# A change to a kernel

A Trainium2 kernel in Tile. Each change is traced through the code before it is run; then its result is given, and at the end why.

## The inputs

From the reference program:

~~~python
kernel_name = 'mk_hybrid_d1_jaxref_r4_ed8cb4'
~~~

The reference program's inputs, by name, type and shape:

~~~text
L0_attn_a_u: float32 [2, 2048, 256]
L0_attn_a_W_in: float32 [1288, 256]
L0_attn_a_conv_w: float32 [768, 4]
L0_attn_a_conv_b: float32 [768]
L0_attn_a_dt_bias: float32 [8]
L0_attn_a_A_log: float32 [8]
L0_attn_a_D: float32 [8]
L0_attn_a_norm_w: float32 [512]
L0_attn_a_W_out: float32 [256, 512]
L0_attn_b_w_qkv: float32 [3072, 256]
L0_attn_b_w_out: float32 [256, 1024]
L0_attn_b_ln_w: float32 [256]
L0_attn_b_ln_b: float32 [256]
L0_ffn_Wr: float32 [8, 256]
L0_ffn_br: float32 [8]
L0_ffn_Wl1: float32 [8, 256, 1024]
L0_ffn_bl1: float32 [8, 1024]
L0_ffn_Wl2: float32 [8, 512, 256]
L0_ffn_bl2: float32 [8, 256]
L0_ffn_biases_N: float32 [8]
~~~

## The kernel

This version passes the check below. Parts that the changes do not touch are left out, as marked.

~~~python
from contextlib import ExitStack
import concourse.bass as bass
import concourse.tile as tile
from concourse import mybir
from concourse.masks import make_identity
from concourse._compat import with_exitstack
F32 = mybir.dt.float32
AF = mybir.ActivationFunctionType
ALU = mybir.AluOpType
AX = mybir.AxisListType
P = 128
DM = 256
KD = DM // P
NB, L = 2, 2048
GT = 4
TG = GT * P
NS = L // TG
EPS = 1e-5
DI = 512
NH, HD = 8, 64
DS = 128
NC = (DI + 2 * DS) // P
KC = 4
AH, AD = 16, 64
AW = AH * AD
NA = AW // P
NE, FH = 8, 512
NHT = FH // P
NT = NB * L
TT = 2 * P
NPT = 2 * NT // TT
NHF = NE - 1
NTT = NPT + NHF
# ... lines 34 to 59 left out
):
    nc = tc.nc
    const = ctx.enter_context(tc.tile_pool(name="const", bufs=1))
    xpool = ctx.enter_context(tc.tile_pool(name="x", bufs=1))
    rt1 = ctx.enter_context(tc.tile_pool(name="rt1", bufs=1))
    rt2 = ctx.enter_context(tc.tile_pool(name="rt2", bufs=2))
    fe = ctx.enter_context(tc.tile_pool(name="fe", bufs=2))
    ctx.enter_context(tc.manual_schedule(engines={mybir.EngineType.SP}))
    lnp = ctx.enter_context(tc.tile_pool(name="ln", bufs=2))
    ps = ctx.enter_context(tc.tile_pool(name="ps", bufs=2, space=bass.MemoryType.PSUM))
    def bank(tag, name):
        return ps.tile([P, 512], F32, tag=tag, name=name)
    order = [(b, s) for s in range(NS) for b in range(NB)]
    xg = {}
    def flat(ap):
        return ap.rearrange("b l d -> (b l) d")
    def x_rows(ap, b, s):
        r = b * L + s * TG
        return ap[r : r + TG, :].rearrange("(t p) d -> p t d", p=P)
    def o_rows(ap, b, s):
        r = order.index((b, s)) * TG
        return ap[r : r + TG, :].rearrange("(t p) d -> p t d", p=P)
    def load_x(b, s, rows):
        xg[b, s] = xpool.tile([P, GT, DM], F32, tag=f"x{(s * NB + b) % 4}", name=f"x{b}{s}")
        nc.sync.dma_start(xg[b, s], rows)
    ident = const.tile([P, P], F32, name="ident")
    make_identity(nc, ident)
    ones = const.tile([P, P], F32, name="ones")
    nc.gpsimd.memset(ones, 1.0)
    tri = const.tile([P, P], F32, name="tri")
# ... lines 90 to 92 left out
    low = const.tile([P, P], F32, name="low")
# ... lines 94 to 96 left out
    mid = const.tile([P, P], F32, name="mid")
    nc.vector.tensor_scalar(mid, tri, tri[:, P // 2 - 1 : P // 2], None, ALU.subtract)
    pair = const.tile([P, P], F32, name="pair")
    nc.gpsimd.memset(pair, 0.0)
    nc.gpsimd.memset(pair[0:AD, 0:AD], 1.0)
    nc.gpsimd.memset(pair[AD:P, AD:P], 1.0)
    before = const.tile([P, NE, NE], F32, name="before")
# ... lines 104 to 112 left out
    mhalf = const.tile([P, GT], F32, name="mhalf")
    nc.gpsimd.memset(mhalf, -0.5)
    load_x(*order[0], x_rows(flat(u), *order[0]))
    ssm_w = tc.tile_pool(name="ssm_w", bufs=1)
    ssm_wp = ssm_w.__enter__()
    w_in_sb = ssm_wp.tile([P, KD, w_in.shape[1]], F32, name="w_in_sb")
    nc.sync.dma_start(w_in_sb, w_in.rearrange("(k p) e -> p k e", p=P))
    def load_const(name, shape, src):
        t = const.tile(shape, F32, name=name)
        nc.sync.dma_start(t, src)
        return t
    conv_w_sb = load_const("conv_w_sb", [P, NC, KC], conv_w)
    conv_b_sb = load_const("conv_b_sb", [P, NC], conv_b)
# ... lines 126 to 131 left out
    w_out_sb = ssm_wp.tile([P, DI // P, DM], F32, name="w_out_sb")
# ... lines 133 to 138 left out
    def count(name, shape, pattern, base=0, mult=0):
        t = const.tile(shape, F32, name=name)
        nc.gpsimd.iota(t, pattern, base=base, channel_multiplier=mult, allow_small_or_imprecise_dtypes=True)
        return t
    region = count("region", [P, NE], [[NT, NE]], base=-1)
    token = const.tile([P, NT // P], I32, name="token")
    nc.gpsimd.iota(token, [[P, NT // P]], base=0, channel_multiplier=1)
# ... lines 146 to 150 left out
    lane = fe.tile([P, nr], I32, tag="xT", name="lane")
    nc.gpsimd.iota(lane, [[1, nr]], base=0, channel_multiplier=nr)
    nc.vector.tensor_scalar(lane, lane, TT - 1, None, ALU.bitwise_and)
    empty = fe.tile([P, nr, 2], F32, tag="gT", name="empty", bufs=1)
# ... lines 155 to 157 left out
    zero = fe.tile([P, 2, DM], F32, tag="y", name="zero")
    nc.gpsimd.memset(zero, 0.0)
    class Aside:
        def __init__(self):
            self.waiting = []
        def add(self, steps):
            self.waiting.append(steps)
        def step(self, n=1):
            while n and self.waiting:
                try:
                    next(self.waiting[0])
                    n -= 1
                except StopIteration:
                    self.waiting.pop(0)
        def rest(self):
            while self.waiting:
                self.step()
    aside = Aside()
    def layernorm(x, name):
        st = lnp.tile([P, GT, 6], F32, tag="st", name=f"st_{name}")
        mv = lnp.tile([P, GT, 2], F32, tag="mv", name=f"mv_{name}")
        for t in range(GT):
            nc.vector.bn_stats(st[:, t, :], x[:, t, :])
            nc.vector.bn_aggr(mv[:, t, :], st[:, t, :])
        yield
        rs = lnp.tile([P, GT], F32, tag="rs", name=f"rs_{name}")
        nc.vector.tensor_scalar(rs, mv[:, :, 1], EPS, None, ALU.add)
        nc.gpsimd.tensor_tensor(rs, rs, mhalf, ALU.pow)
        yield
        xn = lnp.tile([P, GT, DM], F32, tag="xn", name=f"xn_{name}")
        for t in range(GT):
            nc.vector.tensor_scalar(
                xn[:, t, :], x[:, t, :], mv[:, t, 0:1], rs[:, t : t + 1], ALU.subtract, ALU.mult
            )
        return xn
    def transpose_group(dst, xn, name, scale=None, bias=None):
        for k in range(KD):
            pt = bank("T", f"pt_{name}_{k}")
            for t in range(GT):
                nc.tensor.transpose(pt[:, t * P : (t + 1) * P], xn[:, t, k * P : (k + 1) * P], ident)
            if scale is None:
                nc.scalar.copy(dst[:, k, :], pt)
            else:
                nc.scalar.activation(
                    dst[:, k, :], pt, AF.Identity, bias=bias[:, k : k + 1], scale=scale[:, k : k + 1]
                )
    def apart(i, group, reason):
        tc.declare_no_dep(i.ins, group=group, reason=reason)
        tc.add_to_no_dep_group(group, i.ins)
    class Experts:
        def __init__(self, name, acc):
# ... lines 209 to 215 left out
            self.off = rt2.tile([P, NE], F32, tag=f"off{name}", name=f"off0_{name}")
            nc.gpsimd.tensor_copy(self.off, region)
            self.pay = const.tile([P, NT // P, 2, 2], F32, name=f"pay_{name}")
            nc.gpsimd.tensor_copy(
                self.pay[:, :, :, 0].bitcast(I32), token.unsqueeze(2).to_broadcast([P, NT // P, 2])
            )
            self.taken = rt2.tile([P, NE], F32, tag=f"taken{name}", name=f"taken_{name}")
            nc.gpsimd.memset(self.taken, 0.0)
        def prepare(self, b, s, tag):
            name = self.name
            nm = f"{name}{b}{s}"
            x = xg[b, s]
            nc.sync.dma_start(o_rows(self.acc, b, s), x)
            xn = yield from layernorm(x, nm)
            nc.sync.dma_start(o_rows(self.xnd, b, s), xn)
            yield
            xT = rt2.tile([P, KD, TG], F32, tag="rxT", name=f"rxT_{nm}", bufs=1)
            transpose_group(xT, xn, nm)
            pr = bank(tag, f"pr_{nm}")
            for t in range(GT):
                for k in range(KD):
# ... lines 237 to 242 left out
                    )
            yield
            gn, gnn = [P, GT, NE], [P, GT, NE, NE]
            sc = rt2.tile(gn, F32, tag="sc", name=f"sc_{nm}")
# ... lines 247 to 252 left out
            se = rt2.tile(gn, F32, tag="se", name=f"se_{nm}")
            nc.vector.tensor_tensor(se, sc, bias_sb.unsqueeze(1).to_broadcast(gn), ALU.add)
            gt = rt2.tile(gnn, F32, tag="gt", name=f"gt_{nm}")
            eq = rt2.tile(gnn, F32, tag="eq", name=f"eq_{nm}", bufs=1)
# ... lines 257 to 262 left out
            sel = rt2.tile(gn, F32, tag="sel", name=f"sel_{nm}")
            nc.vector.tensor_reduce(sel, gt, AX.X, ALU.add)
            nc.vector.tensor_scalar(sel, sel, 1.5, None, ALU.is_lt)
            yield
            pk = bank(tag, f"pk_{nm}")
            n = GT * NE
# ... lines 269 to 271 left out
            offs = rt2.tile(gn, F32, tag="offs", name=f"offs_{nm}")
            nc.vector.tensor_copy(offs[:, 0, :], self.off)
            for t in range(GT):
                if t + 1 < GT:
                    to = offs[:, t + 1, :]
                else:
                    self.off = to = rt2.tile([P, NE], F32, tag=f"off{name}", name=f"off_{nm}")
                nc.vector.tensor_tensor(to, offs[:, t, :], pk[:, n + t * NE : n + (t + 1) * NE], ALU.add)
            slot = rt2.tile(gn, F32, tag="slot", name=f"slot_{nm}")
            nc.vector.tensor_tensor(slot, offs, pk[:, 0:n].rearrange("p (t n) -> p t n", t=GT), ALU.add)
            nc.vector.tensor_tensor(slot, slot, sel, ALU.mult)
            hi = rt2.tile([P, GT], F32, tag="hi", name=f"hi_{nm}")
            lo = rt2.tile([P, GT], F32, tag="lo", name=f"lo_{nm}")
            nc.vector.tensor_reduce(hi, slot, AX.X, ALU.max)
            nc.vector.tensor_reduce(lo, slot, AX.X, ALU.add)
            at = rt2.tile([P, GT, 2], I32, tag="at", name=f"at_{nm}")
            nc.vector.tensor_tensor(at[:, :, 0], lo, hi, ALU.subtract)
            nc.vector.tensor_copy(at[:, :, 1], hi)
            yield
            mx = rt2.tile([P, GT], F32, tag="mx", name=f"mx_{nm}")
            nc.vector.tensor_reduce(mx, sc, AX.X, ALU.max)
            nc.vector.tensor_tensor(sc, sc, mx.unsqueeze(2).to_broadcast(gn), ALU.subtract)
            nc.scalar.activation(sc, sc, AF.Exp)
            w = rt2.tile(gn, F32, tag="w", name=f"w_{nm}")
            nc.vector.tensor_tensor(w, sel, sc, ALU.mult)
            nc.vector.tensor_reduce(mx, w, AX.X, ALU.add)
            nc.vector.reciprocal(mx, mx)
            nc.vector.tensor_tensor(w, w, mx.unsqueeze(2).to_broadcast(gn), ALU.mult)
            g0 = order.index((b, s)) * GT
            pay = self.pay[:, g0 : g0 + GT]
            nc.vector.tensor_tensor(slot, slot, hi.unsqueeze(2).to_broadcast(gn), ALU.is_equal)
            nc.vector.tensor_tensor(slot, slot, w, ALU.mult)
            nc.vector.tensor_reduce(pay[:, :, 1, 1], slot, AX.X, ALU.add)
            nc.vector.tensor_tensor(w, w, slot, ALU.subtract)
            nc.vector.tensor_reduce(pay[:, :, 0, 1], w, AX.X, ALU.add)
            self.slots = pay, at
        def enter(self):
            pay, at = self.slots
            for t in range(GT):
                for c in range(2):
                    i = nc.gpsimd.indirect_dma_start(
                        out=self.table,
                        out_offset=bass.IndirectOffsetOnAxis(ap=at[:, t, c : c + 1], axis=0),
                        in_=pay[:, t, c, :],
                        in_offset=None,
                    )
                    apart(i, f"table_{self.name}", "slots differ")
                    tc.declare_no_dep(i.ins, group=f"rows_{self.name}", reason="slots of full tiles are taken")
                yield
        def plan_early(self, groups, last):
            m = last - len(self.seq)
            full = (2 * groups * TG - NE * (TT - 1) + TT - 1) // TT
            assert last <= full and 0 < m <= 16
            name = f"{self.name}e{last}"
            def small(tag, shape):
                return rt1.tile([P, *shape], F32, tag=f"{tag}e", name=f"{tag}_{name}")
            cnt = small("cnt", [NE])
            nc.vector.tensor_tensor(cnt, self.off, region, ALU.subtract)
            nf = NT // TT - 1
            over = small("over", [NE, nf])
            nc.vector.tensor_tensor(
                over,
                cnt.unsqueeze(2).to_broadcast([P, NE, nf]),
                fulls.unsqueeze(1).to_broadcast([P, NE, nf]),
                ALU.is_gt,
            )
            left = small("left", [NE])
            nc.vector.tensor_reduce(left, over, AX.X, ALU.add)
            nc.vector.tensor_tensor(left, left, self.taken, ALU.subtract)
            cm = small("cm", [NE, NE])
            nc.vector.tensor_tensor(cm, before, left.unsqueeze(1).to_broadcast([P, NE, NE]), ALU.mult)
            ahead = small("ahead", [NE])
            nc.vector.tensor_reduce(ahead, cm, AX.X, ALU.add)
            cum = small("cum", [NE])
            nc.vector.tensor_tensor(cum, ahead, left, ALU.add)
            tn = [P, m, NE]
            past = small("past", [16, NE])[:, :m, :]
            nc.vector.tensor_tensor(
                past,
                nth[:, :m].unsqueeze(2).to_broadcast(tn),
                cum.unsqueeze(1).to_broadcast(tn),
                ALU.is_ge,
            )
            e = small("e", [16])[:, :m]
            nc.vector.tensor_reduce(e, past, AX.X, ALU.add)
            nc.vector.tensor_tensor(
                past, e.unsqueeze(2).to_broadcast(tn), expert.unsqueeze(1).to_broadcast(tn), ALU.is_equal
            )
            off = small("off", [NE])
            nc.vector.tensor_tensor(off, self.taken, ahead, ALU.subtract)
            nc.vector.tensor_tensor(past, past, off.unsqueeze(1).to_broadcast(tn), ALU.mult)
            row = small("row", [16])[:, :m]
            nc.vector.tensor_reduce(row, past, AX.X, ALU.add)
            nc.vector.tensor_tensor(row, row, nth[:, :m], ALU.add)
            nc.vector.tensor_scalar(row, row, float(TT), None, ALU.mult)
            nc.vector.scalar_tensor_tensor(row, e, float(NT), row, ALU.mult, ALU.add)
            plan_i = rt2.tile([P, 2, 16], I32, tag="plane", name=f"plan_{name}")
            nc.vector.tensor_copy(plan_i[:, 0, :m], e)
            nc.vector.tensor_copy(plan_i[:, 1, :m], row)
            nc.vector.tensor_scalar(ahead, ahead, -1.0, float(m), ALU.mult, ALU.add)
            nc.vector.tensor_scalar(ahead, ahead, 0.0, None, ALU.max)
            nc.vector.tensor_tensor(ahead, ahead, left, ALU.min)
            taken = rt2.tile([P, NE], F32, tag=f"taken{self.name}", name=f"taken_{name}")
            nc.vector.tensor_tensor(taken, self.taken, ahead, ALU.add)
            self.taken = taken
            self.seq += [(f"{self.name}e{len(self.seq) + i}", 2, plan_i, i, groups * TG) for i in range(m)]
            self.fetch(self.next[1] + 2, 0)
        def plan(self):
            name = self.name
            NPT = 2 * NT // TT - len(self.seq)
            NTT = NPT + NHF
            cnt = rt1.tile([P, NE], F32, tag="cnt", name=f"cnt_{name}")
            nc.vector.tensor_tensor(cnt, self.off, region, ALU.subtract)
            nk = NT // P
            over = rt1.tile([P, NE, nk], F32, tag="over", name=f"over_{name}")
            nc.vector.tensor_tensor(
                over,
                cnt.unsqueeze(2).to_broadcast([P, NE, nk]),
                steps.unsqueeze(1).to_broadcast([P, NE, nk]),
                ALU.is_gt,
            )
            def small(tag, shape):
                return rt1.tile([P, *shape], F32, tag=tag, name=f"{tag}_{name}")
            halves, two, odd = small("halves", [NE]), small("two", [NE]), small("odd", [NE])
            nc.vector.tensor_reduce(halves, over, AX.X, ALU.add)
            nc.vector.tensor_reduce(two, over[:, :, 1::2], AX.X, ALU.add)
            nc.vector.scalar_tensor_tensor(odd, two, -2.0, halves, ALU.mult, ALU.add)
            left = small("left", [NE])
            nc.vector.tensor_tensor(left, two, self.taken, ALU.subtract)
            def sums(tag, of):
                cm = small(f"cm{tag}", [NE, NE])
                nc.vector.tensor_tensor(cm, before, of.unsqueeze(1).to_broadcast([P, NE, NE]), ALU.mult)
                cum = small(f"cum{tag}", [NE])
                nc.vector.tensor_reduce(cum, cm, AX.X, ALU.add)
                nc.vector.tensor_tensor(cum, cum, of, ALU.add)
                return cum
            cp, co = sums("p", left), sums("o", odd)
            np_, no = cp[:, NE - 1 :], co[:, NE - 1 :]
            fro = small("fro", [NTT])
            nc.vector.tensor_scalar(fro[:, :NPT], nth[:, :NPT], np_, None, ALU.subtract)
            free = small("free", [1])
            nc.vector.tensor_scalar(free, np_, -1.0, float(NPT), ALU.mult, ALU.add)
            nc.vector.tensor_scalar(free, free, 0.0, None, ALU.max)
            nc.vector.tensor_scalar(fro[:, NPT:], nth[:, :NHF], free, None, ALU.add)
            late = small("late", [NHF])
            nc.vector.tensor_scalar(late, fro[:, NPT:], no, None, ALU.subtract)
            paired = small("paired", [NTT])
            nc.vector.tensor_scalar(paired[:, :NPT], fro[:, :NPT], 0.0, None, ALU.is_lt)
            nc.vector.tensor_scalar(paired[:, NPT:], late, 0.0, None, ALU.is_ge)
            at2 = small("at2", [NHF, NHF // 2])
            twos = steps[:, 1 : 1 + NHF // 2]
            nc.vector.scalar_tensor_tensor(
                at2,
                late.unsqueeze(2).to_broadcast([P, NHF, NHF // 2]),
                float(P // 2),
                twos.unsqueeze(1).to_broadcast([P, NHF, NHF // 2]),
                ALU.mult,
                ALU.is_ge,
            )
            d2 = small("d2", [NHF])
            nc.vector.tensor_reduce(d2, at2, AX.X, ALU.add)
            q = small("q", [NTT])
            nc.vector.tensor_copy(q[:, :NPT], nth[:, :NPT])
            nc.vector.tensor_scalar(q[:, NPT:], d2, float(NPT), None, ALU.add)
            half = small("half", [NTT])
            nc.vector.memset(half, 0.0)
            nc.vector.scalar_tensor_tensor(half[:, NPT:], d2, -2.0, late, ALU.mult, ALU.add)
            tn = [P, NTT, NE]
            def place(tag, at, cum, of):
                past = small("past", [NTT, NE])
                nc.vector.tensor_tensor(
                    past, at.unsqueeze(2).to_broadcast(tn), cum.unsqueeze(1).to_broadcast(tn), ALU.is_ge
                )
                e = small(f"e{tag}", [NTT])
                nc.vector.tensor_reduce(e, past, AX.X, ALU.add)
                nc.vector.tensor_tensor(past, past, of.unsqueeze(1).to_broadcast(tn), ALU.mult)
                n = small(f"n{tag}", [NTT])
                nc.vector.tensor_reduce(n, past, AX.X, ALU.add)
                return e, n, past
            ep, npast, past = place("p", q, cp, left)
            rowp = small("rowp", [NTT])
            nc.vector.tensor_tensor(
                past, ep.unsqueeze(2).to_broadcast(tn), expert.unsqueeze(1).to_broadcast(tn), ALU.is_equal
            )
            nc.vector.tensor_tensor(past, past, self.taken.unsqueeze(1).to_broadcast(tn), ALU.mult)
            nc.vector.tensor_reduce(rowp, past, AX.X, ALU.add)
            nc.vector.tensor_tensor(rowp, rowp, npast, ALU.subtract)
            nc.vector.tensor_tensor(rowp, rowp, q, ALU.add)
            nc.vector.scalar_tensor_tensor(rowp, rowp, 2.0, half, ALU.mult, ALU.add)
            eo, _, past = place("o", fro, co, odd)
            nc.vector.tensor_tensor(
                past, eo.unsqueeze(2).to_broadcast(tn), expert.unsqueeze(1).to_broadcast(tn), ALU.is_equal
            )
            nc.vector.tensor_tensor(past, past, two.unsqueeze(1).to_broadcast(tn), ALU.mult)
            rowo = small("rowo", [NTT])
            nc.vector.tensor_reduce(rowo, past, AX.X, ALU.add)
            nc.vector.tensor_scalar(rowo, rowo, 2.0, None, ALU.mult)
            for a, b in ((ep, eo), (rowp, rowo)):
                nc.vector.tensor_tensor(a, a, b, ALU.subtract)
                nc.vector.tensor_tensor(a, a, paired, ALU.mult)
                nc.vector.tensor_tensor(a, a, b, ALU.add)
            nc.vector.tensor_scalar(rowp, rowp, float(P), None, ALU.mult)
            nc.vector.scalar_tensor_tensor(rowp, ep, float(NT), rowp, ALU.mult, ALU.add)
            plan_i = rt1.tile([P, 2, NTT], I32, tag="plan", name=f"plan_{name}")
# ... lines 476 to 484 left out
        def tile(self, i, shape, tag, dtype=F32, bufs=2):
            nm, _, _, _, early = self.seq[i]
            pool = fe if early or i % 2 else self.f2
            return pool.tile(shape, dtype, tag=tag, name=f"{tag}_{nm}", bufs=bufs)
        def rows(self, i):
            nm, nh, plan_i, j, _ = self.seq[i]
            r = nc.sync.value_load(plan_i[0:1, 1, j : j + 1], min_val=0, max_val=NE * NT)
            tab = fe.tile([P, 2, 2], F32, tag="tab", name=f"tab_{nm}", bufs=28)
            i_ = nc.sync.dma_start(
                tab[:, :nh, :], self.table[bass.ds(r, nh * P), :].rearrange("(h p) c -> p h c", p=P)
            )
            if self.seq[i][4]:
                tc.add_to_no_dep_group(f"rows_{self.name}", i_.ins)
            self.tabs[i] = tab
        def load(self, i):
# ... lines 500 to 502 left out
            w1 = self.tile(i, [P, KD, 2 * FH], "w1")
            nc.sync.dma_start(w1, wl1[one].rearrange("n (k p) f -> p (n k) f", p=P))
            w2 = self.tile(i, [P, NHT, DM], "w2")
            nc.sync.dma_start(w2, wl2[one].rearrange("n (k p) d -> p (n k) d", p=P))
            b1 = fe.tile([P, 2 * NHT], F32, tag="b1", name=f"b1_{nm}", bufs=4)
            nc.sync.dma_start(b1, bl1[:, one, :].rearrange("p n j -> p (n j)"))
            b2 = self.tile(i, [P, DM], "b2")
# ... lines 510 to 512 left out
            xs = self.tile(i, [P, 2, DM], "xs")
            self.ts[i] = dict(nm=nm, nh=nh, tab=tab, w1=w1, w2=w2, b1=b1, b2=b2, ids=ids, xs=xs)
        def gather(self, i, h):
            t = self.ts.get(i)
            if t is not None and h < t["nh"]:
                nc.gpsimd.indirect_dma_start(
                    out=t["xs"][:, h, :],
                    out_offset=None,
                    in_=self.xnd[: self.seq[i][4] or NT + TT, :],
                    in_offset=bass.IndirectOffsetOnAxis(ap=t["ids"][:, h, 0:1], axis=0),
                )
        def fetch(self, tables, tiles, gather=True):
            while self.next[0] < min(tables, len(self.seq)):
                self.rows(self.next[0])
                self.next[0] += 1
            while self.next[1] < min(tiles, len(self.seq)):
                self.load(self.next[1])
                self.next[1] += 1
                if gather:
                    for h in range(2):
                        self.gather(self.next[1] - 1, h)
        def turn(self, i):
            t = self.ts[i]
            nm, nh = t["nm"], t["nh"]
            n = nh * P
            pt = bank("B" if self.seq[i][4] else "T", f"pxs_{nm}")
            for k in range(KD):
                for h in range(nh):
# ... lines 541 to 543 left out
            xT = fe.tile([P, KD * TT], F32, tag="xT", name=f"xT_{nm}")
            nc.scalar.copy(xT[:, : KD * n], pt[:, : KD * n])
            t["xT"] = xT[:, : KD * n].rearrange("p (k t) -> p k t", k=KD)
        def up_part(self, t, i, tag):
# ... lines 548 to 559 left out
            sa = fe.tile([P, TT], F32, tag="sa", name=f"sa_{nm}_{i}", bufs=3)
# ... lines 561 to 564 left out
        def up(self, i):
            t = self.ts[i]
            nm = t["nm"]
            pool = fe if i % 2 else self.f2
            t["gT"] = pool.tile([P, NHT, TT], F32, tag="gT", name=f"gT_{nm}", bufs=1)
            if t["nh"] == 2:
                for j in range(NHT):
                    self.up_part(t, j, "AB"[j % 2])
                return
            for q in range(2):
                p = bank("AB"[q], f"pab_{nm}_{q}")
# ... lines 576 to 583 left out
                u = self.f2.tile([P, FH], F32, tag=f"u{q}", name=f"u{q}_{nm}", bufs=1)
                if q:
                    nc.vector.tensor_copy(u, p)
                else:
                    nc.scalar.copy(u, p)
                t["u", q] = u
        def fold(self, i):
            t = self.ts[i]
            nm = t["nm"]
            if t["nh"] == 2:
                return
            ps2 = []
            for q in range(2):
# ... lines 597 to 600 left out
            sa = self.f2.tile([P, FH], F32, tag="sh", name=f"sh_{nm}", bufs=1)
# ... lines 602 to 607 left out
        def down(self, i, tag, then):
# ... lines 609 to 620 left out
            y = self.tile(i, [P, 2, DM], "y")
            by = fe.tile([P, 2, DM], F32, tag="by", name=f"by_{nm}", bufs=1)
# ... lines 623 to 628 left out
            for h in range(nh):
                n = self.seq[then][1] if then in self.ts else 0
                if n == 2 or n and h:
                    self.gather(then, h if n == 2 else 0)
                elif h:
                    nc.gpsimd.memset(fe.tile([P, 1], F32, tag="sep", name=f"sep_{nm}"), 0.0)
# ... lines 635 to 644 left out
        def early(self, ready):
            i = 0
            while True:
                while i >= len(self.seq):
                    yield
                if not self.seq[i][4]:
                    return
                full = sum(t[4] > 0 for t in self.seq)
                self.fetch(min(i + 2, full), min(i + 2, full))
                self.fetch(full, 0)
                self.turn(i)
                t = self.ts[i]
                t["gT"] = fe.tile([P, NHT, TT], F32, tag="gT", name=f"gT_{t['nm']}", bufs=1)
                for j in range(NHT):
                    self.up_part(t, j, "B")
                    if j % 2:
                        yield
                self.down(i, "B", None)
                i += 1
                yield
        def run(self):
            ahead = 3
            first = next(i for i, t in enumerate(self.seq) if not t[4])
            n = len(self.seq)
            with (
                tc.tile_pool(name=f"f2{self.name}", bufs=2) as self.f2,
# ... lines 671 to 673 left out
            ):
                self.fetch(first + ahead + 1, first + ahead)
                self.turn(first)
                for i in range(first, n):
                    self.fetch(i + ahead + 2, i + ahead + 1, gather=False)
                    self.up(i)
                    if i + 1 < n:
                        self.turn(i + 1)
                    if i > first:
                        self.down(i - 1, "C", i + ahead)
                    else:
                        for h in range(2):
                            self.gather(i + ahead, h)
                    self.fold(i)
                    if i == first + 2:
                        yield
                self.down(n - 1, "C", None)
    ffn = Experts("f", tc.dram_tile([NT + TT, DM], F32, name="resid"))
    last = Experts("g", tc.dram_tile([NT + TT, DM], F32, name="final"))
    with tc.tile_pool(name="ssm1", bufs=1) as s1, tc.tile_pool(name="ssm2", bufs=2) as s2:
        aneg = s1.tile([P, NH], F32, name="aneg")
# ... lines 695 to 702 left out
        for b in range(NB):
            tails[b] = s1.tile([P, NC, KC - 1], F32, tag=f"tail{b}", name=f"tail{b}")
            nc.gpsimd.memset(tails[b], 0.0)
            state[b] = s1.tile([P, DI], F32, tag=f"h{b}", name=f"h{b}")
            nc.gpsimd.memset(state[b], 0.0)
        ZX = DI + NC * P
        def project(b, s):
            nm = f"{b}{s}"
            xn = yield from layernorm(xg[b, s], f"a{nm}")
            yield
            xT = s2.tile([P, KD, TG], F32, tag="xT", name=f"xT_{nm}")
            transpose_group(xT, xn, f"a{nm}")
            yield
            pd = bank("B", f"pd_{nm}")
            for t in range(GT):
# ... lines 718 to 725 left out
            v = s2.tile([P, GT, NH], F32, tag="v", name=f"v_{nm}")
# ... lines 727 to 732 left out
            e = s2.tile([P, GT, NH], F32, tag="e", name=f"e_{nm}")
            nc.vector.scalar_tensor_tensor(e, v, -1.0, v, ALU.mult, ALU.max)
            nc.scalar.activation(e, e, AF.Exp, scale=-1.0)
            r = s2.tile([P, GT, NH], F32, tag="r", name=f"r_{nm}")
# ... lines 737 to 739 left out
            q = s2.tile([P, GT, NH], F32, tag="q", name=f"q_{nm}")
            nc.vector.tensor_tensor(q, r, r, ALU.mult)
            g = s2.tile([P, GT, NH], F32, tag="g", name=f"g_{nm}")
# ... lines 743 to 746 left out
            dt = s2.tile([P, GT, NH], F32, tag="dt", name=f"dt_{nm}")
            nc.vector.tensor_scalar(dt, v, 0.0, None, ALU.max)
            nc.vector.scalar_tensor_tensor(dt, g, 2.0, dt, ALU.mult, ALU.add)
            da = s2.tile([P, GT, NH], F32, tag="da", name=f"da_{nm}")
            nc.vector.tensor_tensor(da, dt, aneg.unsqueeze(1).to_broadcast([P, GT, NH]), ALU.mult)
            yield
            pe = bank("B", f"pe_{nm}")
            daf = da.rearrange("p t h -> p (t h)")
# ... lines 755 to 760 left out
            row = s2.tile([n, P], F32, tag="row", name=f"row_{nm}")
            nc.scalar.copy(row, pe[0:n, P : 2 * P])
            nc.sync.dma_start(sums[b, s], row)
            cum = s2.tile([P, GT, NH], F32, tag="cum", name=f"cum_{nm}")
            nc.scalar.copy(cum.rearrange("p t h -> p (t h)"), pe[:, 3 * n : 4 * n])
            dec = s2.tile([P, 3, GT, NH], F32, tag="dec", name=f"dec_{nm}")
            nc.scalar.activation(dec.rearrange("p j t h -> p (j t h)"), pe[:, 0 : 3 * n], AF.Exp)
            yield
            pre = s1.tile([P, NC, KC - 1 + TG], F32, tag="pre", name=f"pre_{nm}")
            xc = s2.tile([P, NC, TG], F32, tag="xc", name=f"xc_{nm}")
            nc.gpsimd.tensor_copy(pre[:, :, 0 : KC - 1], tails[b])
            for c in range(NC):
# ... lines 773 to 798 left out
                nc.scalar.activation(xc[:, c, :], xc[:, c, :], AF.Silu)
                yield
            nc.gpsimd.tensor_copy(tails[b], pre[:, :, TG:])
            groups[b, s] = dict(xT=xT, xc=xc, dt=dt, cum=cum, dec=dec)
        def spread(b, s, t):
            lb = s2.tile([P, NH, P], F32, tag="lb", name=f"lb_{b}{s}{t}")
            nc.sync.dma_start(
                lb.rearrange("p h i -> p (h i)"),
                sums[b, s][t * NH : (t + 1) * NH, :].rearrange("h i -> (h i)").partition_broadcast(P),
            )
            return lb
        def chunk_front(b, s, t, g, lb):
            nm = f"{b}{s}{t}"
# ... lines 812 to 816 left out
            sz = s2.tile([P, DI], F32, tag="sz", name=f"sz_{nm}")
            nc.scalar.activation(sz, pz, AF.Silu)
            lt = s2.tile([P, NH, P], F32, tag="lt", name=f"lt_{nm}", bufs=3)
# ... lines 820 to 828 left out
            dtx = s2.tile([P, DI], F32, tag="dtx", name=f"dtx_{nm}")
            dtxh = dtx.rearrange("p (h d) -> p h d", h=NH)
            nc.vector.tensor_tensor(dtxh, pxh, g["dt"][:, t, :].unsqueeze(2).to_broadcast(per_head), ALU.mult)
            xd = s2.tile([P, DI], F32, tag="xd", name=f"xd_{nm}")
# ... lines 833 to 838 left out
            bt = s2.tile([P, P], F32, tag="bt", name=f"bt_{nm}")
            nc.scalar.copy(bt, pb[:, 0:P])
            gm = s2.tile([P, P], F32, tag="gm", name=f"gm_{nm}")
            nc.vector.tensor_tensor(gm, pb[:, P : 2 * P], tri, ALU.mult)
            wx = s2.tile([P, DI], F32, tag="wx", name=f"wx_{nm}")
# ... lines 844 to 849 left out
            nc.vector.tensor_tensor(lt, lt, gm.unsqueeze(1).to_broadcast([P, NH, P]), ALU.mult)
            return dict(lt=lt, dtx=dtx, xd=xd, bt=bt, wx=wx, sz=sz)
        def chunk_back(b, s, t, g, f):
            nm = f"{b}{s}{t}"
# ... lines 854 to 858 left out
            y = s2.tile([P, DI], F32, tag="y", name=f"y_{nm}", bufs=3)
# ... lines 860 to 881 left out
            nc.gpsimd.tensor_tensor(y, y, f["sz"], ALU.mult)
            return y
        def chunk_out(b, s, t, y):
            nm = f"{b}{s}{t}"
            yt = s2.tile([P, DI], F32, tag="yt", name=f"yt_{nm}")
            ss = s2.tile([P, 1], F32, tag="ss", name=f"ss_{nm}")
            nc.scalar.activation(yt, y, AF.Square, accum_out=ss)
            nc.vector.tensor_scalar(ss, ss, 1.0 / DI, EPS, ALU.mult, ALU.add)
            nc.gpsimd.tensor_tensor(ss, ss, mhalf[:, 0:1], ALU.pow)
            pt = bank("T", f"pty_{nm}")
            for c in range(DI // P):
                nc.tensor.transpose(pt[:, c * P : (c + 1) * P], y[:, c * P : (c + 1) * P], ident)
            nc.scalar.copy(yt, pt)
            po = bank("C", f"po_{nm}")
            for c in range(DI // P):
                nc.tensor.matmul(
                    po[:, 0:DM],
                    yt[:, c * P : (c + 1) * P],
                    w_out_sb[:, c, :],
                    start=(c == 0),
                    stop=(c == DI // P - 1),
                )
            x = xg[b, s][:, t, :]
            nc.vector.scalar_tensor_tensor(x, po[:, 0:DM], ss, x, ALU.mult, ALU.add)
        chunks = [(b, s, t) for b, s in order for t in range(GT)]
        groups = {}
        for _ in project(*order[0]):
            pass
        lbs = {i: spread(*chunks[i]) for i in range(2)}
        front = chunk_front(*chunks[0], groups[order[0]], lbs.pop(0))
        done, routed, between = None, 0, iter(())
        EARLY = {3: 5, 4: 9, 5: 13, 6: 17, 7: 21}
        tiles, late = Aside(), Aside()
        tiles.add(ffn.early(None))
        def routing(b, s):
            nonlocal routed
            yield from ffn.prepare(b, s, "B")
            late.add(entering(routed + 1))
            routed += 1
            if routed + 3 < len(order):
                load_x(*order[routed + 3], x_rows(flat(u), *order[routed + 3]))
        def entering(n):
            if n < len(order):
                for _ in range(3):
                    yield
            yield from ffn.enter()
            if n in EARLY:
                ffn.plan_early(n, EARLY[n])
        for i, (b, s, t) in enumerate(chunks):
            j = order.index((b, s)) + 1
            if t == 0 and j < len(order):
                aside.add(project(*order[j]))
            aside.step(2)
            late.step()
            if t == GT - 1:
                while aside.waiting and j < len(order) and order[j] not in groups:
                    aside.step()
            tiles.step()
            this = front
            if i + 2 < len(chunks):
                lbs[i + 2] = spread(*chunks[i + 2])
            if i + 1 < len(chunks):
                nb, ns, nt = chunks[i + 1]
                front = chunk_front(nb, ns, nt, groups[nb, ns], lbs.pop(i + 1))
            late.step()
            tiles.step()
            aside.step(3)
            y = chunk_back(b, s, t, groups[b, s], this)
            late.step()
            tiles.step()
            aside.step(3)
            late.step()
            if done is not None:
                chunk_out(*done)
                if done[2] == GT - 1:
                    aside.waiting.insert(0, routing(*done[:2]))
# ... lines 958 to 960 left out
        aside.rest()
        late.rest()
    ssm_w.__exit__(None, None, None)
    attw = ctx.enter_context(tc.tile_pool(name="attw", bufs=1))
    w_qkv_sb = attw.tile([P, KD, 3, AW], F32, name="w_qkv_sb")
    w_o_sb = attw.tile([P, NA, DM], F32, name="w_o_sb")
    ffn.plan()
    tiles.rest()
    late = ffn.run()
    next(late)
    nc.sync.dma_start(w_qkv_sb.rearrange("p k j e -> p k (j e)"), w_qkv.rearrange("(k p) e -> p k e", p=P))
    nc.sync.dma_start(w_o_sb, w_o.rearrange("(k p) d -> p k d", p=P))
    for _ in late:
        pass
    with tc.tile_pool(name="att1", bufs=1) as a1, tc.tile_pool(name="att2", bufs=2) as a2:
        SCALE = DM ** -0.5
        wvT = a1.tile([P, NA, TG], F32, tag="oT0", name="wvT")[:, :, :DM]
        for c in range(0, NA, 2):
            pt = bank("T", f"pwv_{c}")
            for i in range(2):
                for k in range(KD):
                    nc.tensor.transpose(
                        pt[:, (i * KD + k) * P : (i * KD + k + 1) * P],
                        w_qkv_sb[:, k, 2, (c + i) * P : (c + i + 1) * P],
                        ident,
                    )
            nc.scalar.copy(wvT[:, c : c + 2, :], pt.rearrange("p (c d) -> p c d", c=2))
        w_ov = a1.tile([P, KD, DM], F32, name="w_ov")
        pw = bank("T", "pwov")
        for k in range(KD):
            for c in range(NA):
                nc.tensor.matmul(
                    pw[:, k * DM : (k + 1) * DM],
                    wvT[:, c, k * P : (k + 1) * P],
                    w_o_sb[:, c, :],
                    start=(c == 0),
                    stop=(c == NA - 1),
                )
        nc.scalar.copy(w_ov.rearrange("p k d -> p (k d)"), pw)
        inputs = {}
        def entered(experts, b, s):
            yield from experts.prepare(b, s, "T")
            yield from experts.enter()
        def front(s):
            xT, mvs, rss = [], [], []
            for i in range(2):
                load_x(i, s, o_rows(ffn.acc, i, s))
            for i in range(2):
                x = xg[i, s]
                st = lnp.tile([P, GT, 6], F32, tag="st", name=f"st_l{i}{s}")
                mv = lnp.tile([P, GT, 2], F32, tag="mv", name=f"mv_l{i}{s}")
                for t in range(GT):
                    nc.vector.bn_stats(st[:, t, :], x[:, t, :])
                    nc.vector.bn_aggr(mv[:, t, :], st[:, t, :])
                rs = lnp.tile([P, 2, GT], F32, tag="rs2", name=f"rs_l{i}{s}")
                nc.vector.tensor_scalar(rs[:, 0, :], mv[:, :, 1], EPS, None, ALU.add)
                nc.vector.tensor_scalar(rs[:, 1, :], mv[:, :, 1], 1.0 + EPS, EPS * EPS, ALU.mult, ALU.add)
                nc.gpsimd.tensor_tensor(rs, rs, mhalf.unsqueeze(1).to_broadcast([P, 2, GT]), ALU.pow)
                mvs.append(mv)
                rss.append(rs)
                yield
            for i in range(2):
                x, mv, rs = xg[i, s], mvs[i], rss[i]
                xn = lnp.tile([P, GT, DM], F32, tag="xn", name=f"xn_m{i}{s}")
                for t in range(GT):
                    nc.vector.tensor_scalar(
                        xn[:, t, :], x[:, t, :], mv[:, t, 0:1], rs[:, 1, t : t + 1], ALU.subtract, ALU.mult
                    )
                yield
                t = a2.tile([P, KD, TG], F32, tag=f"xT{i}", name=f"axT_{i}{s}")
                transpose_group(t, xn, f"m{i}{s}", lnw_sb, lnb_sb)
                xT.append(t)
                yield
            xd = a2.tile([P, KD, TG], F32, tag="xdT", name=f"axd_{s}")
            for k in range(KD):
                nc.vector.tensor_tensor(xd[:, k, :], xT[0][:, k, :], xT[1][:, k, :], ALU.subtract)
            inputs[s] = xT, xd
            yield
            for i in range(2):
                x, mv, rs = xg[i, s], mvs[i], rss[i]
                nc.vector.scalar_tensor_tensor(mv[:, :, 0], mv[:, :, 0], -1.0, rs[:, 0, :], ALU.mult, ALU.mult)
                nc.vector.tensor_scalar(rs[:, 0, :], rs[:, 0, :], 1.0, None, ALU.add)
                for t in range(GT):
                    nc.vector.tensor_scalar(
                        x[:, t, :], x[:, t, :], rs[:, 0, t : t + 1], mv[:, t, 0:1], ALU.mult, ALU.add
                    )
                yield
        def attend(s):
            xT, xd = inputs.pop(s)
            oT = [a1.tile([P, NA, TG], F32, tag=f"oT{i}", name=f"oT_{i}{s}") for i in range(2)]
            def proj(tag, j, c, src, nm):
                p = bank(tag, nm)
                for k in range(KD):
                    nc.tensor.matmul(
                        p,
                        w_qkv_sb[:, k, j, c * P : (c + 1) * P],
                        src[:, k, :],
                        start=(k == 0),
                        stop=(k == KD - 1),
                    )
                return p
            def scores(c):
                nm = f"{s}{c}"
                pk = proj("A", 1, c, xd, f"pk_{nm}")
                kd = a2.tile([P, TG], F32, tag="kd", name=f"kd_{nm}")
                nc.scalar.mul(kd, pk, SCALE)
                qk = []
                for i in range(2):
                    pq = proj("A", 0, c, xT[i], f"pq_{nm}{i}")
                    t = a2.tile([P, TG], F32, tag=f"qk{i}", name=f"qk{i}_{nm}")
                    nc.vector.tensor_tensor(t, pq, kd, ALU.mult)
                    qk.append(t)
                return qk
            def mix(c, qk):
                nm = f"{s}{c}"
                pvd = proj("B", 2, c, xd, f"pvd_{nm}")
                for i in range(2):
                    psc = bank("C", f"psc_{nm}{i}")
                    nc.tensor.matmul(psc, pair, qk[i], start=True, stop=True)
                    t = a2.tile([P, TG], F32, tag=f"pr{i}", name=f"pr{i}_{nm}")
                    nc.scalar.activation(t, psc, AF.Sigmoid)
                    nc.vector.tensor_tensor(oT[i][:, c, :], pvd, t, ALU.mult)
# ... lines 1083 to 1099 left out
                            stop=(k == KD - 1),
                        )
                for i in range(2):
                    po = bank("C", f"pao_{s}{i}{t}")
                    for j in range(2):
                        for c in range(NA):
                            nc.tensor.matmul(
                                po[:, j * DM : (j + 1) * DM],
                                oT[i][:, c, (t + j) * P : (t + j + 1) * P],
                                w_o_sb[:, c, :],
                                start=(c == 0),
                                stop=(c == NA - 1),
                            )
                    x = xg[i, s][:, t : t + 2, :]
                    nc.vector.tensor_tensor(x, pv.rearrange("p (t d) -> p t d", t=2), x, ALU.add)
                    nc.vector.tensor_tensor(x, po.rearrange("p (t d) -> p t d", t=2), x, ALU.add)
        aside.add(front(0))
        aside.rest()
        tiles = Aside()
        tiles.add(last.early(None))
        for s in range(NS):
            if s:
                for b in range(NB):
                    aside.add(entered(last, b, s - 1))
            if s + 1 < NS:
                aside.add(front(s + 1))
            attend(s)
            aside.rest()
        last.plan_early(NB * (NS - 1), 5)
        tiles.step()
        for b in range(NB):
            aside.add(entered(last, b, NS - 1))
        aside.rest()
        last.plan()
        tiles.rest()
    for _ in last.run():
        pass
    for k, (b, s) in enumerate(order):
        q = nc.sync if k % 2 else nc.scalar
        q.dma_start(
            out[b, s * TG : (s + 1) * TG, :].rearrange("(p r) d -> p (r d)", p=P),
            last.acc[k * TG : (k + 1) * TG, :].rearrange("(p r) d -> p (r d)", p=P),
        )
_OUT = ((NB, L, DM), "float32")
def _laid_out(i):
    import numpy as np
    def a(x):
        return np.ascontiguousarray(np.asarray(x))
    def g(name):
        return np.asarray(i[name])
    def columns(v):
        return a(v.reshape(-1, P).T)
    m, b, f = "L0_attn_a_", "L0_attn_b_", "L0_ffn_"
    return {
        "u": a(g(m + "u")),
        "w_in": a(g(m + "W_in").T),
        "conv_w": a(g(m + "conv_w").reshape(NC, P, KC).transpose(1, 0, 2)),
# ... lines 1157 to 1174 left out
def kernel(**inputs):
    import numpy as _np
    import concourse.bacc as _bacc
    import concourse.tile as _tile
    from concourse import mybir as _mybir
    from concourse.bass_utils import run_bass_kernel_spmd as _run
    nc = _bacc.Bacc("TRN2", target_bir_lowering=False, num_devices=1)
    arrays, args = {}, []
    for name, v in _laid_out(inputs).items():
        arrays[f"in_{name}_dram"] = v
        args.append(nc.dram_tensor(f"in_{name}_dram", v.shape, _mybir.dt.from_np(v.dtype), kind="ExternalInput").ap())
    shape, dtype = _OUT
    args.append(nc.dram_tensor("out_0_dram", shape, _mybir.dt.from_np(_np.dtype(dtype)), kind="ExternalOutput").ap())
    with _tile.TileContext(nc) as tc:
        kernel_body(tc, *args)
    r = _run(nc, [arrays], core_ids=[0])
    return r.results[0]["out_0_dram"]
~~~

## The check

Each version is built for the chip and then run in the instruction-level simulator with its race detector on. The run must end, and the outputs must be finite and agree with the reference within bounds. A version can fail by a data race, a semaphore race, a deadlock, NaN or inf, wrong values, a read of memory that it has not written, or a refusal by the build. The simulator fills memory that was never written with NaN and refuses most reads of bytes that still belong to an earlier tile. Tile gives a tile its slot at its first write; tiles of one tag take their slots in the order in which the code first writes them, while other ready work may be reordered; a deadlock over slots is found when the kernel is built.

## Change 1, to the kernel above

~~~diff
--- before.py
+++ after.py
@@ -922,7 +922,7 @@
                 load_x(*order[routed + 3], x_rows(flat(u), *order[routed + 3]))
         def entering(n):
             if n < len(order):
-                for _ in range(3):
+                for _ in range(3 if n < 4 else 7):
                     yield
             yield from ffn.enter()
             if n in EARLY:
~~~

### Trace

1. The diff has one hunk, inside `entering(n)`. The idle loop `for _ in range(3)` becomes `range(3 if n < 4 else 7)`. For n = 4..7 four more yields precede `ffn.enter()` and `ffn.plan_early`. n = 8 skips the loop as before, and n = 1..3 are unchanged. No tile, tag, shape or operand is new. What moves is when the scatters into `self.table` are traced, and when `plan_early` reads `self.off`, `self.taken` and the length of `self.seq`.

2. Steps needed by one `entering(n)`. `enter` yields four times, once per t. Before the change, steps #1-3 idle, #4-7 scatter, and #8 runs `plan_early` and ends. After it, for n = 4..7, #1-7 idle, #8-11 scatter, and #12 plans. `Aside.step` does not count the StopIteration.

3. When `entering` starts. Group g's last chunk gets its `chunk_out` in iteration 4g+4, which inserts `routing` at the front of `aside`. Iteration 4g+5 gives `aside` 2+3+3 = 8 steps. The printed yields of `prepare` are six (two in `layernorm`, four of its own), so it ends on the seventh step, in the third batch. `late.add(entering(routed + 1))` follows, and the last `late.step()` of that iteration is #1. Parts of `prepare` are left out; a further yield there could only start `entering` later.

4. Middle trip, g = 3, n = 4. #1 falls in iteration 17, #2-5 in 18, #6-9 in 19, #10-13 in 20. #12 is in iteration 20. Does the next `prepare` change `self.off` or `self.slots` before that? Group 4's routing is inserted at the end of iteration 20 and steps from 21. The plan still sees four groups, so this trip closes.

5. Do the early tiles suffer from the later plan? The first five tiles, planned in iteration 15, take 3 `tiles.step` each, 15 in all: one in 15, twelve in 16-19, two in 20 before #12. The generator would otherwise only yield at `while i >= len(self.seq)`. The assertion's m stays 9-5 = 4. Closed.

6. Last trip, g = 6, n = 7. Routing is inserted in iteration 28 and ends in 29. #1 is in 29, #2-5 in 30, #6-9 in 31. The loop has 32 chunks, so 31 is the last. Before the change #8 was inside iteration 31, and `plan_early(7, 21)` ran there. Now only #8 and #9 run: t = 0 and 1 are scattered, and two scatter steps and the plan remain.

7. After the printed part of the loop come lines 958-960, left out, then `aside.rest()` and only then `late.rest()`. Group 7 (the eighth) still needs its `chunk_out` and routing, since the loop reaches `chunk_out` one iteration late; `aside.rest()` is the printed place where that routing drains. So the eighth group's `prepare` runs before `late.rest()` and assigns `self.off = to = ...`, adding that group's counts.

8. Does the suspended `enter` scatter the wrong group's data? `pay, at = self.slots` ran at #8, before the reassignment, and its `at` tile is one of two buffers of its tag. That closes.

9. Does the plan stay right? `cnt` is now `self.off` minus `region` for eight groups, while only seven have been entered. `left` counts full tiles over 8192 entries, about 1024 per expert or four tiles of 256; with seven groups the mean is 896, three full tiles. Experts are filled in order through `before`, so an early expert past its fourth tile gets that tile among the four planned. Its rows include slots of the eighth group.

10. What orders those slots? `late.rest()` runs `plan_early`, whose `self.fetch(self.next[1] + 2, 0)` emits table reads, and then `entering(8)` emits the eighth group's scatters. The scatters carry `declare_no_dep(... group=f"rows_{self.name}", reason="slots of full tiles are taken")`, and early rows join with `add_to_no_dep_group`. Tile therefore puts no wait between the SP read and the Pool scatter. The declared reason is false for these rows. The Trainium skill's DMA page says two DMAs are not ordered without waiting on a completion semaphore.

11. Further on, the gather uses `self.xnd[: self.seq[i][4] ...]`, here 7·512 = 3584 rows, while eighth-group tokens are 3584..4095. The index leaves the view, and the dependency on those `xnd` rows is missing as well. This follows the unordered table read.

12. Ranking: the table read against the scatter comes first, an unordered pair in DRAM. The out-of-range gather, or wrong values from a stale table entry, comes after it. Only a routing in which the four tiles hold no eighth-group row would escape. The forecast is a data race on the expert table.

Verdict before the run: it fails with a data race (chance of passing: 8 in 100).

### Result

The version failed with a data race.

~~~text
RaceCondition: Single-core race (core 0)
READ(table_f_160) without proper synchronization with prior op WRITE(table_f_160) that updates DMASW2_49 to 256, but this READ only waited on DMASW2_49 >= 240. Both are SDMA packets (numbered per (queue, engine) ring, over the whole run, in the order their producers registered them): prior is packet #122 on SWDGE queue 0 (qPoolDynamic) engine 1; current is packets on HWDGE queue of SP (qSPDynamicHW) engines 0,1,2,3,4,5,6,7,8,9,10,11,12,13,14,15 (#169 on engine 0): different DMA queues, and nothing but a waited semaphore orders packets across queues. Remedy: wait the earlier DMA's semaphore bef [cut]
Prior Instruction I-6348 :  PL DMACopy wait:S[DVE_49]>=1219 out=[dt.float32@table_f_160_set:[[2, 33024], [1, 2]]] in=[dt.float32@pay_f_167_set+114:[[128, 128], [1, 2]], dt.int32@at_f13_6258_set+1:[[8, 128], [1, 1]], R[Pool_last_index_6346]] queue=qPoolDynamic mode=Copy oob_is_err=True cce_op=AluOpType.bypass single_packet=False ant_dge_precooked=False  update:S[DMASW2_49]+=16
Current Instruction I-6342 :  SP DMACopy wait:S[DMAHW1_49]>=336 out=[dt.float32@tab_fe18_6341_set:[[4, 128], [2, 2], [1, 2]], R64[SP_bcreg0_lo:SP_bcreg0_hi]] in=[dt.float32@table_f_160_set:R[SP_tmp_18537][[2, 128], [256, 2], [1, 2]], R64[SP_bcreg0_lo:SP_bcreg0_hi]] queue=qSPDynamicHW mode=Copy oob_is_err=True cce_op=AluOpType.bypass single_packet=False ant_dge_precooked=True  update:S[DMAHW1_49]+=16
~~~

## Trying a fix

Step 10 found it: I-6348 scatters into `table_f_160` from `at_f13` and `pay_f_167`+114, the eighth group; I-6342 reads tile `fe18`, planned for seven. As long as it reads `self.off`, `plan_early(7, 21)` must precede that `prepare`. Draining `late` where `routing` begins ensures this and keeps the longer idle loop.

~~~diff
--- before.py
+++ after.py
@@ -916,4 +916,5 @@
         def routing(b, s):
             nonlocal routed
+            late.rest()
             yield from ffn.prepare(b, s, "B")
             late.add(entering(routed + 1))
~~~

The last two scatter steps and the plan for n = 7 now come before the eighth `prepare` reassigns `self.off`, so only tiles full after seven groups are read. For n = 4, 5, 6 the plan ends in iterations 20, 24, 28, before the next routing, so the drain finds nothing. No tile is added. The remaining risk is a second fault in the shifted order, or left-out lines 958-960 that bypass `routing`; both seem unlikely. Chance of passing: 90 in 100.

The patched version passed the check.

The run confirms that draining `late` at the head of `routing` removes the race; the patched version was not run on a chip. It cures the fault: `plan_early` reads `self.off` of seven groups again. All seven idle steps stay. The last trip's remaining steps ran after the chunk loop in change 1 as well; they now come before the eighth `prepare` instead of after it. That the eighth group goes through `routing` was a guess at lines 958-960.

## Why change 1 failed

The deciding rule is the code's own claim, "slots of full tiles are taken": an early read may go unordered only if later groups cannot write its rows. Planning before the next `prepare` kept that true. A chip could be harmed: the Trainium skill's DMA page orders dependent DMAs only by a waited completion semaphore, and a read that came first would find slots not yet filled.

The trace in hindsight. Steps 6, 7, 9 and 10 decided it, and they hold. Recounted: four `late.step()` and three `tiles.step()` an iteration; #8 and #9 in iteration 31; 15 tile steps before #12 in iteration 20; means of 1024 and 896 entries an expert.

Steps 3 and 7 rest partly on left-out lines. Step 9 argued from mean counts; the message settles that an early tile did read an eighth-group row. Step 11's out-of-view gather (tokens 3584..4095 against 3584 rows) was not reached; the patched version does not have it, since its plan counts seven groups.

To carry over. When a generator step is delayed, check which mutable object state it reads at its new time, above all at the final drain, and whether a no-dependency declaration rests on the old value.
